# A change to a kernel

A Trainium2 kernel in raw Bass. Each change is traced through the code before it is run; then its result is given, and at the end why.

## The inputs

From the reference program:

~~~python
kernel_name = 'mk_lm_tower_d2_tok_ids256_r4_970864'
~~~

The reference program's inputs, by name, type and shape:

~~~text
x: int32 [32, 128]
fside_1S_w_gate: float32 [1, 128]
L0_tok_emb_table: float32 [250001, 64]
L0_tok_fourier_table: float32 [250001, 64]
L0_tok_visit_table: float32 [250001, 24]
L0_tok_w_proj: float32 [64, 88]
L0_tok_b_gate: float32 [1]
L0_ffn_hl_w: float32 [4, 16, 64]
L0_ffn_hl_b: float32 [4, 16]
L0_ffn_wq: float32 [4, 4, 16, 16]
L0_ffn_wk: float32 [4, 16, 16]
L0_ffn_wv: float32 [4, 16, 16]
L0_ffn_gate_w: float32 [4, 4, 64]
L0_ffn_gate_b: float32 [4, 4]
L0_ffn_ln_g: float32 [16]
L0_ffn_ln_b: float32 [16]
L0_ffn_fc1_w: float32 [16, 16]
L0_ffn_fc1_b: float32 [16]
L0_ffn_fc2_w: float32 [16, 16]
L0_ffn_fc2_b: float32 [16]
L0_ffn_fnorm_g: float32 [16]
L0_ffn_fnorm_b: float32 [16]
L0_ffn_fgate_w: float32 [4, 64]
L1_attn_Wk: float32 [64, 64]
L1_attn_Wv: float32 [64, 64]
L1_attn_Wr: float32 [64, 64]
L1_attn_Wo: float32 [64, 64]
L1_attn_Wk_ffn: float32 [64, 256]
L1_attn_Wv_ffn: float32 [256, 64]
L1_attn_Wr_ffn: float32 [64, 64]
L1_attn_g1: float32 [64]
L1_attn_b1: float32 [64]
L1_attn_g2: float32 [64]
L1_attn_b2: float32 [64]
L1_attn_spatial_decay: float32 [64]
L1_attn_spatial_first: float32 [64]
L1_ffn_W1: float32 [64, 256]
L1_ffn_b1: float32 [256]
L1_ffn_Wg: float32 [256, 8]
L1_ffn_bg: float32 [8]
L1_ffn_Wd: float32 [8, 256, 64]
L1_ffn_bd: float32 [8, 64]
~~~

## The kernel

This version passes the check below. Parts that the changes do not touch are left out, as marked.

~~~python
from contextlib import ExitStack
import concourse.bass as bass
from concourse import mybir
ALU = mybir.AluOpType
ACT = mybir.ActivationFunctionType
AX = mybir.AxisListType
F32 = mybir.dt.float32
F16 = mybir.dt.float16
F32R = mybir.dt.float32r
BF16 = mybir.dt.bfloat16
I32 = mybir.dt.int32
U32 = mybir.dt.uint32
P = 128
C = 64
NH = 4
NE = 4
D = C // NH
BANK = 512
LN_EPS = 1e-5
FFN_EPS = 1e-8
FSCALE = 64.0
MASKED = -1e30
NEG = -1e38
MAX_GATE = 0.2
BLEND = 0.8
def tower(nc, a, out, stop_after=4):
    B, S = a["x"].shape
    NT = B
    NP = NT // 2
    T = B * S
    TP = T // 2
    NQ = TP // BANK
    assert S == P and NT % 8 == 0
    EMB = a["L0_tok_emb_table"].shape[1]
    FOUR = a["L0_tok_fourier_table"].shape[1]
    VIS = a["L0_tok_visit_table"].shape[1]
    GEO = FOUR + VIS
    ITEMS = a["L0_tok_emb_table"].shape[0]
    HID = a["L1_ffn_W1"].shape[1]
    EX = a["L1_ffn_Wd"].shape[0]
    GT = 8
    GROUPS = [(g * GT, (g + 1) * GT) for g in range(NT // GT)]
    NG = len(GROUPS)
    STORES = [(0, NP), (NP, NP + GT), (NP + GT, NT - 2), (NT - 2, NT)]
    ctx = ExitStack()
    with ctx:
        def sb(name, shape, dt=F32):
            return ctx.enter_context(nc.sbuf_tensor(name, shape, dt))
        sems = {}
        def sem(name):
            if name not in sems:
                sems[name] = ctx.enter_context(nc.semaphore(name))
            return sems[name]
        ident = sb("ident", [P, P])
        ident2 = sb("ident2", [P, C])
        ident16 = sb("ident16", [P, P], F16)
        x_int = sb("x_int", [NT, P], I32)
        x_f = sb("x_f", [NT, P])
        idx = sb("idx", [P, NT], U32)
        idf = sb("idf", [P, NT])
        valid = sb("valid", [P, NT])
        gate_w = sb("gate_w", [P, EMB + C])
        gate_b = sb("gate_b", [P, 1])
        wproj = sb("wproj", [C, GEO])
        wprojT = sb("wprojT", [GEO, C])
        R1 = sb("R1", [P, 8192])
        R2 = sb("R2", [P, 8192])
        R3 = sb("R3", [P, 8192])
        gate_in = R3[:, 0:NT * P].rearrange("p (t c) -> p t c", t=NT)
        geo_raw = [x[:, 0:NP * GEO].rearrange("p (t c) -> p t c", t=NP) for x in (R2, R1[:, T + T // 2:])]
        geoT = R3[0:GEO, 6144:7168].rearrange("p (z n) -> p z n", z=2)
        glogit = sb("glogit", [P, NT])
        gate = sb("gate", [P, NT])
        h = sb("h", [P, NT, C])
        xc = sb("xc", [P, NT, C])
        sq = sb("sq", [P, NT, C])
        fn = sb("fn", [P, NT, C])
        prod = sq[:, :, :].rearrange("p (t z) c -> p t (z c)", z=2)
        st = [sb(f"st{i}", [P, 8, NT]) for i in range(2)]
        stD = sb("stD", [P, 8, NT * NH])
        F4 = sb("F4", [P, NT, 4 * C], F16)
        F_hi = F4[:, :, C:2 * C]
        F_lo = F4[:, :, 2 * C:3 * C]
        ps = ctx.enter_context(nc.psum_tensor("ps", [P, 8, BANK], F32))
        A_hl = R1[:, 0:T // 2].bitcast(F16)
        M_hh = R1[:, T // 2:T].bitcast(F16)
        M_ll = R1[:, T:T + T // 2].bitcast(F16)
        e32 = R2[:, 0:4096].rearrange("p (u n) -> p u n", u=4)
        eh = R2[:, 4096:6144].bitcast(F16).rearrange("p (u n) -> p u n", u=4)
        el = R2[:, 6144:8192].bitcast(F16).rearrange("p (u n) -> p u n", u=4)
        attT = R3[:, 0:T]
        racc = sb("racc", [P, NT, 4])
        zero16 = sb("zero16", [P, P], F16)
        act_warm = sb("act_warm", [P, 2])
        ident_bf = sb("ident_bf", [P, P], BF16)
        masked = sb("masked", [P, NH, P], BF16)
        own_rows = sb("own_rows", [P, 2 * NH])
        own_head = sb("own_head", [P, NH])
        WCOL = {"hl": 0, "wq0": 128, "wq1": 320, "wq2": 512, "wq3": 704, "wk": 896, "wv": 1088, "fc1": 1216,
                "fc2": 1344, "fg": 1472, "gate0": 1600, "gate1": 1728}
        wn = R3[:, 4096:4096 + 1856]
        WT = sb("WT", [P, 14 * P + 40])
        wT_hl = WT[:, 0:P]
        wT_q = [[WT[:, (1 + 2 * e + par) * P:(2 + 2 * e + par) * P] for par in range(2)] for e in range(NE)]
        wT_k = [WT[:, (9 + par) * P:(10 + par) * P] for par in range(2)]
        wT_v = WT[:, 11 * P:12 * P]
        wT_fc1 = WT[:, 12 * P:13 * P]
        wT_fc2 = WT[:, 13 * P:14 * P]
        wT_fg = WT[:, 14 * P:14 * P + 2 * NH]
        wT_gate = [WT[:, 14 * P + 8 + 16 * c:14 * P + 24 + 16 * c] for c in range(2)]
        cols = sb("cols", [P, 17])
        HL_B, FC1_B, G1, B1, G2, B2, DECAY, FIRST, HID_B, W_COL, U_COL = [*range(9), 10, 11]
        LN_G, LN_B, FC2_B, FG_COL, FB_COL = range(12, 17)
        rows = sb("rows", [P, 8, C])
        FN_G, FN_B, GATE_B, EX_B = range(4)
        sx = sb("sx", [P, NT, C])
        kept = sb("kept", [P, NT, C])
# ... lines 118 to 122 left out
        PT = R1[:, 4096:8192].rearrange("p (z e n) -> p z e n", z=2, e=NE)
        O4 = R2[:, 0:4 * NH * C].rearrange("p (t n) -> p t n", t=4)
        mixed4 = R2[:, 1024:1280].rearrange("p (t c) -> p t c", t=4)
        KZ = sb("KZ", [P, 2, 2 * BANK], F32R)
# ... lines 127 to 146 left out
        WK, WV, WR, WO, WRF = range(5)
# ... lines 148 to 160 left out
        coef = sb("coef", [P, NT, EX])
        tmp8 = sb("tmp8", [P, NT, EX])
        rank = sb("rank", [P, EX])
        coefT = sb("coefT", [P, 2 * P])
        xp = R3[:, 2 * TP:3 * TP].rearrange("p (t c) -> p t c", c=C)
        block = ctx.enter_context(nc.Block())
        def bc(ap, n):
            return ap.unsqueeze(2).broadcast_to(tuple(ap.shape) + (n,))
        def row(ap, t):
            return ap.unsqueeze(1).broadcast_to((ap.shape[0], t, ap.shape[1]))
        class Chain:
            def __init__(self, eng, name):
                self.eng, self.sem, self.n = eng, sem(name), 0
            def __call__(self, ins):
                self.n += 1
                ins.then_inc(self.sem, 1)
                self.eng.wait_ge(self.sem, self.n)
        NORMS = ("ln2", "mix", "hx", "ln3", "ln5", "ln6")
        TURNS = ("x", "fx", "fo", "x4", "x5", "x6")
        def nth(name):
            return NG + NORMS.index(name) + 1
        def nth_half(name, half):
            return NG + 2 * NORMS.index(name) + half + 1
        def turned(name, q):
            return TURNS.index(name) * NQ + q + 1
        def turned_out(name, q):
            return TURNS.index(name) * (NQ // 2) + q // 2 + 1
        def refined_rstd(dve, ch, s):
            ch(dve.reciprocal(s[:, 2, :], s[:, 5, :]))
            ch(dve.tensor_tensor(s[:, 6, :], s[:, 2, :], s[:, 2, :], ALU.mult))
            ch(dve.tensor_tensor(s[:, 6, :], s[:, 6, :], s[:, 4, :], ALU.mult))
            ch(dve.tensor_scalar(s[:, 6, :], s[:, 6, :], -0.5, 1.5, ALU.mult, ALU.add))
            ch(dve.tensor_tensor(s[:, 2, :], s[:, 2, :], s[:, 6, :], ALU.mult))
        def scaled(dve, dst, x, r, w, name):
            n = x.shape[1]
            for half in (slice(0, n // 2), slice(n // 2, n)):
                dve.tensor_tensor(dst[:, half, :], x[:, half, :], bc(r[:, half], w), ALU.mult).then_inc(sem(name), 1)
        def layer_norm_stats(dve, ch, name, x, s, eps=LN_EPS, w=C, arrives=None):
            xcv = xc[:, :, :].rearrange("p t (n d) -> p (t n) d", d=w)
            sqv = sq[:, :, :].rearrange("p t (n d) -> p (t n) d", d=w)
            if arrives is None:
                last = dve.tensor_reduce(s[:, 0, :], x, AX.X, ALU.add)
            else:
                for q in range(NQ):
                    part = slice(q * x.shape[1] // NQ, (q + 1) * x.shape[1] // NQ)
                    dve.wait_ge(sem(arrives), q + 1)
                    last = dve.tensor_reduce(s[:, 0, part], x[:, part, :], AX.X, ALU.add)
            ch(last)
            ch(dve.tensor_scalar(s[:, 1, :], s[:, 0, :], 1.0 / w, None, ALU.mult))
            groups = x.shape[1]
            halves = [slice(0, groups // 2), slice(groups // 2, groups)]
            for half in halves:
                dve.tensor_tensor(xcv[:, half, :], x[:, half, :], bc(s[:, 1, half], w), ALU.subtract)\
                    .then_inc(sem("ln_centred"), 1)
            for i, half in enumerate(halves):
                dve.wait_ge(sem("ln_squared"), nth_half(name, i))
                last = dve.tensor_reduce(s[:, 3, half], sqv[:, half, :], AX.X, ALU.add)
                ch(last)
            dve.tensor_scalar(s[:, 4, :], s[:, 3, :], 1.0 / w, eps, ALU.mult, ALU.add).then_inc(sem("ln_var"), 1)
            dve.wait_ge(sem("ln_root"), nth(name))
            dve.wait_ge(sem("ln_var"), nth(name))
            refined_rstd(dve, ch, s)
            return xcv
        def ln_act(act, name, s):
            act.activation(act_warm[:, 1:2], act_warm[:, 0:1], ACT.Sqrt)
            for i in range(2):
                ts = slice(i * NT // 2, (i + 1) * NT // 2)
                act.wait_ge(sem("ln_centred"), nth_half(name, i))
                act.activation(sq[:, ts, :], xc[:, ts, :], ACT.Square).then_inc(sem("ln_squared"), 1)
            act.wait_ge(sem("ln_var"), nth(name))
            act.activation(s[:, 5, :], s[:, 4, :], ACT.Sqrt).then_inc(sem("ln_root"), 1)
        HALF = T // 2
        SLOT = HALF // 2
        STEPS = 2 * NT
        U = 4
        SEGMENTS = [(0, 0, 3), (0, 3, STEPS // U), (1, 0, STEPS // U)]
        BEFORE = [(0, 1), (2, 3), ()]
        def iterations(eng, it0, it1, body):
            if it1 - it0 == 1:
                body(it0)
            elif it1 - it0 > 1:
                with eng.Fori(it0, it1) as it:
                    body(it)
        SPLITS = [(A_hl, C), (M_hh, 0), (M_ll, 2 * C)]
        FG = [(m, q) for q in range(NT // 8) for m in range(3)]
        def fg_range(g):
            return GROUPS[g][0] * 3 // GT, GROUPS[g][1] * 3 // GT
        def fT_out(eng, g):
            m, q = FG[g]
            eng.wait_ge(sem("fT_done"), g + 1)
            dst = SPLITS[m][0][:, q * 1024:(q + 1) * 1024]
            src = ps[:, 4 + g % 4, :].bitcast(F16)
            name = f"fT_out{g % 2}"
            if g % 2:
                eng.tensor_copy(dst, src).then_inc(sem(name), 1)
            else:
                eng.activation(dst, src, ACT.Copy).then_inc(sem(name), 1)
        def geo_act(act, g):
            act.wait_ge(sem("geo_transposed"), g + 1)
            if g >= 2:
                act.wait_ge(sem("geo_projected"), g - 1)
            act.activation(geoT[:, g % 2, :], ps[0:GEO, 4 + g % 2, :], ACT.Copy).then_inc(sem("geoT_ready"), 1)
        def geo_dve(dve, g):
            ts = slice(4 * g, 4 * g + 4)
            dve.wait_ge(sem("geo_projected"), g + 1)
            dve.tensor_tensor(gate_in[:, ts, EMB:], ps[:, 6 + g % 2, 0:4 * C].rearrange("p (t c) -> p t c", t=4),
                              bc(valid[:, ts], C), ALU.mult).then_inc(sem("geo_taken"), 1)
        def tokens_act(act, g):
            ts, s = slice(*GROUPS[g]), st[0]
            for i in range(ts.start // 4, ts.stop // 4):
                geo_act(act, i)
            act.wait_ge(sem("glogit_ready"), g + 1)
            act.activation(gate[:, ts], glogit[:, ts], ACT.Exp, scale=-1.0).then_inc(sem("gate_exp"), 1)
            act.activation(act_warm[:, 1:2], act_warm[:, 0:1], ACT.Sqrt)
            act.wait_ge(sem("ln_centred"), g + 1)
            act.activation(sq[:, ts, :], xc[:, ts, :], ACT.Square).then_inc(sem("ln_squared"), 1)
            act.wait_ge(sem("ln_var"), g + 1)
            act.activation(s[:, 5:8:2, ts], s[:, 4:8:2, ts], ACT.Sqrt).then_inc(sem("ln_root"), 1)
            act.wait_ge(sem("f_ready"), g + 1)
            act.activation(F4[:, ts, 0:C], fn[:, ts, :], ACT.Copy, scale=FSCALE).then_inc(sem("f_doubled"), 1)
            act.wait_ge(sem("f_split"), g + 1)
            act.activation(F4[:, ts, 3 * C:], F_lo[:, ts, :], ACT.Copy).then_inc(sem("f_doubled"), 1)
            for i in range(*fg_range(g)):
                if i % 2 == 0:
                    fT_out(act, i)
        def tokens_dve(dve, ch, g):
            ts, s = slice(*GROUPS[g]), st[0]
            for i in range(ts.start // 4, ts.stop // 4):
                geo_dve(dve, i)
            dve.wait_ge(sem("geo_taken"), ts.stop // 4)
            for i in range(ts.start // GT, ts.stop // GT):
                dve.wait_ge(sem(f"gathered{i}"), 16 * 3 * GT)
            n = ts.stop - ts.start
            ch(dve.tensor_tensor(prod[:, 0:n, :], gate_in[:, ts, :], row(gate_w[:, :], n), ALU.mult))
            ch(dve.tensor_reduce(glogit[:, ts], prod[:, 0:n, :], AX.X, ALU.add))
            dve.tensor_scalar(glogit[:, ts], glogit[:, ts], gate_b[:, :], None, ALU.add).then_inc(sem("glogit_ready"), 1)
            dve.wait_ge(sem("gate_exp"), g + 1)
            ch(dve.tensor_scalar(gate[:, ts], gate[:, ts], 1.0, None, ALU.add))
            ch(dve.reciprocal(gate[:, ts], gate[:, ts]))
            ch(dve.scalar_tensor_tensor(gate[:, ts], gate[:, ts], MAX_GATE, valid[:, ts], ALU.mult, ALU.mult))
            ch(dve.tensor_tensor(xc[:, ts, :], gate_in[:, ts, EMB:], bc(gate[:, ts], C), ALU.mult))
            ch(dve.tensor_tensor(h[:, ts, :], xc[:, ts, :], gate_in[:, ts, 0:EMB], ALU.add))
            ch(dve.tensor_reduce(s[:, 0, ts], h[:, ts, :], AX.X, ALU.add))
            ch(dve.tensor_scalar(s[:, 1, ts], s[:, 0, ts], 1.0 / C, None, ALU.mult))
            dve.tensor_tensor(xc[:, ts, :], h[:, ts, :], bc(s[:, 1, ts], C), ALU.subtract).then_inc(sem("ln_centred"), 1)
            dve.wait_ge(sem("ln_squared"), g + 1)
            ch(dve.tensor_reduce(s[:, 6, ts], sq[:, ts, :], AX.X, ALU.add))
            dve.tensor_scalar(s[:, 4, ts], s[:, 6, ts], 1.0 / C, LN_EPS, ALU.mult, ALU.add).then_inc(sem("ln_var"), 1)
            dve.wait_ge(sem("ln_root"), g + 1)
            refined_rstd(dve, ch, s[:, :, ts])
            ch(dve.tensor_tensor(s[:, 6, ts], s[:, 7, ts], s[:, 2, ts], ALU.mult))
            ch(dve.tensor_scalar(s[:, 6, ts], s[:, 6, ts], 1e-12, None, ALU.max))
            ch(dve.reciprocal(s[:, 6, ts], s[:, 6, ts]))
            ch(dve.tensor_tensor(s[:, 6, ts], s[:, 6, ts], s[:, 2, ts], ALU.mult))
            dve.tensor_tensor(fn[:, ts, :], xc[:, ts, :], bc(s[:, 6, ts], C), ALU.mult).then_inc(sem("f_ready"), 1)
            dve.wait_ge(sem("f_ready"), g + 1)
            ch(dve.tensor_scalar(F_hi[:, ts, :], fn[:, ts, :], FSCALE, None, ALU.mult))
            dve.scalar_tensor_tensor(F_lo[:, ts, :], fn[:, ts, :], FSCALE, F_hi[:, ts, :], ALU.mult, ALU.subtract)\
                .then_inc(sem("f_split"), 1)
            for i in range(*fg_range(g)):
                if i % 2:
                    fT_out(dve, i)
        def tokens_pe(pe, g):
            t0, t1 = GROUPS[g]
            if g:
                pe.wait_ge(sem("fT_out0"), fg_range(g)[0] - fg_range(g)[0] // 2)
                pe.wait_ge(sem("fT_out1"), fg_range(g)[0] // 2)
            if g >= 2:
                pe.wait_ge(sem("exp_done"), SEGMENTS[0][2] * U)
            pe.wait_ge(sem(f"gathered{g}"), 16 * 3 * GT)
            for i in range(t0 // 4, t1 // 4):
                for k in range(4):
                    t = 4 * i + k
                    last = pe.transpose(ps[0:GEO, 4 + i % 2, k * P:(k + 1) * P], geo_raw[t // NP][:, t % NP, :],
                                        ident[:, :])
                last.then_inc(sem("geo_transposed"), 1)
            for i in range(t0 // 4, t1 // 4):
                pe.wait_ge(sem("geoT_ready"), i + 1)
                for k in range(4):
                    last = pe.matmul(ps[:, 6 + i % 2, k * C:(k + 1) * C], geoT[:, i % 2, k * P:(k + 1) * P],
                                     wprojT[:, :], start=True, stop=True)
                last.then_inc(sem("geo_projected"), 1)
            pe.wait_ge(sem("f_split"), g + 1)
            pe.wait_ge(sem("f_doubled"), 2 * g + 2)
            pe.wait_ge(sem("geo_taken"), t1 // 4)
            if g == 0:
                pe.wait_ge(sem("ident_ready"), 2)
            for i in range(*fg_range(g)):
                if i >= 4 + fg_range(g)[0]:
                    pe.wait_ge(sem(f"fT_out{i % 2}"), (i - 4) // 2 + 1)
                m, q = FG[i]
                bank = ps[:, 4 + i % 4, :].bitcast(F16)
                for k in range(GT):
                    last = pe.transpose(bank[:, k * P:(k + 1) * P], F4[:, GT * q + k, SPLITS[m][1]:SPLITS[m][1] + P],
                                        ident16[:, :])
                last.then_inc(sem("fT_done"), 1)
        def turn_weights(pe):
            pe.wait_ge(sem("wn_in"), 16 * WN_LOADS)
            def turn(bank, col, name, n, off=0):
                w = WCOL[name] + off
                return pe.transpose(ps[:, bank, col:col + n], wn[0:n, w:w + P], ident[0:n, 0:n])
            turns = [("hl", 0)] + [(f"wq{e}", C * (1 - par)) for e in range(NE) for par in range(2)]\
                + [("wk", C * (1 - par)) for par in range(2)] + [("wv", 0)]
            for i, (name, off) in enumerate(turns):
                last = turn(i // 4, i % 4 * P, name, P, off)
                if i % 4 == 3:
                    last.then_inc(sem("wT_done"), 1)
            turn(3, 0, "fc1", P)
            turn(3, P, "fc2", P)
            turn(3, 2 * P, "fg", 2 * NH)
            turn(3, 2 * P + 8, "gate0", NH * NE)
            turn(3, 2 * P + 24, "gate1", NH * NE).then_inc(sem("wT_done"), 1)
        def attention_act(act):
            for seg, (half, it0, it1) in enumerate(SEGMENTS):
                base = half * STEPS
                for g in BEFORE[seg]:
                    tokens_act(act, g)
                    if g == 0:
                        for i in range(4):
                            n = min(BANK, 14 * P + 40 - i * BANK)
                            act.wait_ge(sem("wT_done"), i + 1)
                            act.activation(WT[:, i * BANK:i * BANK + n], ps[:, i, 0:n], ACT.Copy)\
                                .then_inc(sem("WT_ready"), 1)
                act.activation(act_warm[:, 1:2], act_warm[:, 0:1], ACT.Exp)
                def exponentials(it):
                    for u in range(U):
                        slot = u % 2
                        s_in = ps[:, 4 + 2 * slot:6 + 2 * slot, :]
                        act.wait_ge(sem("scores_done"), it * U + base + u + 1)
                        if slot == 0:
                            act.activation(eh[:, u, :].rearrange("p (b n) -> p b n", b=2), s_in, ACT.Exp,
                                           scale=1.0 / FSCALE ** 2)
                        act.activation(e32[:, u, :].rearrange("p (b n) -> p b n", b=2), s_in, ACT.Exp,
                                       scale=1.0 / FSCALE ** 2,
                                       accum_out=racc[:, bass.ds(it * (U // 2) + u // 2, 1), 2 * half + slot])\
                            .then_inc(sem("exp_done"), 1)
                iterations(act, it0, it1, exponentials)
                if it1 < STEPS // U:
                    continue
                act.wait_ge(sem("att_done"), half + 1)
                act.activation(attT[:, half * HALF:half * HALF + SLOT].rearrange("p (b n) -> p b n", b=2),
                               ps[:, 0:2, :], ACT.Copy).then_inc(sem("att_out_act"), 1)
            act.activation(act_warm[:, 1:2], act_warm[:, 0:1], ACT.Sqrt)
            for q in range(4):
                ts = slice(q * 8, (q + 1) * 8)
                act.wait_ge(sem("fcm_dve"), q + 1)
                act.activation(sq[:, ts, :], xc[:, ts, :], ACT.Square).then_inc(sem("fcm_act"), 1)
            act.wait_ge(sem("fcm_dve"), 8)
            act.activation(st[1][:, 5, :], st[1][:, 4, :], ACT.Sqrt).then_inc(sem("fcm_act"), 1)
        def attention_dve(dve, ch):
            for seg, (half, it0, it1) in enumerate(SEGMENTS):
                base = half * STEPS
                for g in BEFORE[seg]:
                    tokens_dve(dve, ch, g)
                def split(it):
                    for u in range(U):
                        dve.wait_ge(sem("exp_done"), it * U + base + u + 1)
                        if u % 2 == 1:
                            dve.tensor_copy(eh[:, u, :], e32[:, u, :]).then_inc(sem("eh_done"), 1)
                            dve.wait_ge(sem("eh_done"), it * (U // 2) + base // 2 + u // 2 + 1)
                        dve.tensor_tensor(el[:, u, :], e32[:, u, :], eh[:, u, :], ALU.subtract)\
                            .then_inc(sem("e_split"), 1)
                iterations(dve, it0, it1, split)
                if it1 < STEPS // U:
                    continue
                dve.wait_ge(sem("att_done"), half + 1)
# ... lines 427 to 448 left out
        def attention_pe(pe):
            def scores(half, slot, j):
                for c in range(2):
                    col = half * HALF + slot * SLOT + c * BANK
                    lhs = A_hl[:, bass.ds(j * P, P)]
                    pe.matmul(ps[:, 4 + 2 * slot + c, :], lhs, M_hh[:, col:col + BANK], start=True, stop=False)
                    last = pe.matmul(ps[:, 4 + 2 * slot + c, :], lhs, M_ll[:, col:col + BANK], start=False, stop=True)
                last.then_inc(sem("scores_done"), 1)
            def weigh(slot, u, j):
                for part in (eh, el):
                    for c in range(2):
                        pe.matmul(ps[:, 2 * slot + c, :], F4[:, bass.ds(j, 1), C:3 * C].rearrange("p t c -> p (t c)"),
                                  part[:, u, c * BANK:(c + 1) * BANK], start=False, stop=False, skip_group_check=True)
            for seg, (half, it0, it1) in enumerate(SEGMENTS):
                base = half * STEPS
                for g in BEFORE[seg]:
                    tokens_pe(pe, g)
                    if g == 0:
                        turn_weights(pe)
                n = fg_range(max(g for b in BEFORE[:seg + 1] for g in b))[1]
                pe.wait_ge(sem("fT_out0"), n - n // 2)
                pe.wait_ge(sem("fT_out1"), n // 2)
# ... lines 471 to 473 left out
                if it0 == 0:
                    pe.wait_ge(sem("WT_ready"), 4)
                    for c in range(4):
                        pe.matmul(ps[:, c, :], zero16[:, :], M_hh[:, c * BANK:(c + 1) * BANK], start=True, stop=False,
                                  skip_group_check=True)
                for slot in range(2):
                    scores(half, slot, it0 * (U // 2))
                pe.wait_ge(sem("exp_done"), base + it0 * U + 1)
                scores(half, 0, it0 * (U // 2) + 1)
                def steps(it, last=False):
                    for u in range(U):
                        if u == 0 or not last:
                            pe.wait_ge(sem("exp_done"), it * U + base + u + 2)
                            scores(half, (u + 1) % 2, it * (U // 2) + (u + 3) // 2)
                        pe.wait_ge(sem("e_split"), it * U + base + u + 1)
                        weigh(u % 2, u, it * (U // 2) + u // 2)
                iterations(pe, it0, it1 - 1, steps)
                steps(it1 - 1, last=True)
                if it1 < STEPS // U:
                    continue
                for c in range(4):
                    last = pe.matmul(ps[:, c, :], zero16[:, :], M_hh[:, c * BANK:(c + 1) * BANK], start=False,
                                     stop=True, skip_group_check=True)
                last.then_inc(sem("att_done"), 1)
            pe.wait_ge(sem("att_out_act"), 2)
            pe.wait_ge(sem("att_out_dve"), 2)
            for t in range(NT):
                last = pe.matmul(ps[:, t // 8, t % 8 * C:(t % 8 + 1) * C], attT[:, t * P:(t + 1) * P], ident2[:, :],
                                 start=True, stop=True)
                if t % 8 == 7:
                    last.then_inc(sem("att_token"), 1)
        WN_LOADS, COL_LOADS, ROW_LOADS, WL_LOADS = 2 * (1 + NH * (NE + 4) + 1) + NH, 2 + 8 + 12 + 2 + 5 * P // D, 2 * NH + 2, 10 + 4 + 4 + P // EX
        wn_loads, col_loads, row_loads = [], [], []
        def transpose_pairs(pe, src, first_bank, ready):
            for p in range(NP):
                if p % (NP // 2) == 0:
                    pe.wait_ge(sem(ready), 1 + p // (NP // 2))
                last = pe.transpose(ps[:, first_bank + p // 4, p % 4 * P:(p % 4 + 1) * P],
                                    src[:, 2 * p:2 * p + 2, :].rearrange("p t c -> p (t c)"), ident[:, :])
                if p % 4 == 3:
                    last.then_inc(sem("pairs_turned"), 1)
        def project(pe, w, src, name, first_bank):
            for q in range(NQ):
                pe.matmul(ps[:, first_bank + q, :], w, src[:, q * BANK:(q + 1) * BANK], start=True, stop=True)\
                    .then_inc(sem(name), 1)
        def batches(eng, one):
            for b in range(4):
                one(b, b // 2, b, b, 0)
            with eng.Fori(1, NT // 4 - 1) as it:
                for m in range(4):
                    one(it * 4 + m, it * 2 + m // 2, m, None, it)
            for b in range(NT - 4, NT + 3):
                one(b, b // 2, b % 4, b, b // 4)
        def has(n, lo, hi=NT):
            return n is None or lo <= n < hi
        def grouped(n, m, step):
            return m == step and has(n, 4, NT)
# ... lines 531 to 547 left out
        SXT_BANKS = (7, 4, 5, 6)
        def heads_pool(pool):
# ... lines 550 to 560 left out
            last.then_inc(sem("rank_ready"), 1)
            def stage_sxT(p, first=False):
                if not first:
                    pool.wait_ge(sem("q_done"), p * 2)
                pool.tensor_copy(sxs[:, :], sxT[:, bass.ds(p * P, P)]).then_inc(sem("sxs_ready"), 1)
            def spread_keys(b, par, n):
                if n is None or n >= 2:
                    pool.wait_ge(sem("S_done"), (b - 1) * 4)
                for i, part in enumerate((kh, kl)):
                    last = pool.tensor_tensor(KZ[:, par, i * BANK:(i + 1) * BANK].rearrange("p (n t) -> p n t", t=P),
                                              row(part[:, par * P:(par + 1) * P], NH), bc(own_head[:, :], P), ALU.mult)
                last.then_inc(sem("kz_ready"), 1)
            pool.wait_ge(sem("sxT_ready"), 1)
            stage_sxT(0, True)
            pool.wait_ge(sem("sxT_ready"), NQ)
            pool.wait_ge(sem("masks_ready"), 2)
# ... lines 577 to 602 left out
        def heads_pe(pe):
            transpose_pairs(pe, fn, 0, "ln2_done")
            pe.wait_ge(sem("WT_ready"), 4)
            for q in range(NQ):
                pe.wait_ge(sem(f"pairs_out{q % 2}"), turned_out("x", q))
                pe.matmul(ps[:, SXT_BANKS[q], :], wT_hl, xT[:, q * BANK:(q + 1) * BANK], start=True, stop=True)\
                    .then_inc(sem("sxT_done"), 1)
            pe.wait_ge(sem("masks_ready"), 1)
            def project_k(p):
                pe.wait_ge(sem("sxs_ready"), p + 1)
                for par in range(2):
                    pe.matmul(ps[:, 7, par * P:(par + 1) * P], wT_k[par], sxs[:, :], start=True, stop=True)
                pe.transpose(ps[:, 7, 3 * P:4 * P], sxs[:, :], ident[:, :]).then_inc(sem("k_done"), 1)
            def project_v(p):
                pe.matmul(ps[:, 7, 3 * P:4 * P], sxs[:, :], wT_v, start=True, stop=True).then_inc(sem("v_done"), 1)
            def project_q(b, par):
                for e in range(NE):
                    last = pe.matmul(ps[:, 7, e * P:(e + 1) * P], wT_q[e][par], sxs[:, :], start=True, stop=True)
                last.then_inc(sem("q_done"), 1)
            project_k(0)
# ... lines 623 to 628 left out
            def one(b, p, m, n, it):
                par, z = m % 2, m // 2
                for e in range(NE):
# ... lines 632 to 634 left out
                    if has(n, 0):
# ... lines 636 to 641 left out
                        pe.matmul(ps[:, e, :], ident_bf[:, :], masked[:, :, :].rearrange("p n t -> p (n t)"),
                                  start=False, stop=True).then_inc(sem("S_done"), 1)
                    if e == 3 and par == 1 and has(n, 0, NT - 2):
                        if n is not None and n < 3:
# ... lines 646 to 655 left out
                    if has(n, 1, NT + 1):
                        if n is None or 4 * n + e - 5 > 0:
                            pe.wait_ge(sem("PT_out"), b * 4 + e - 5)
                        for g in range(NH):
                            last = pe.transpose(ps[:, 4 + e % 2, g * P:(g + 1) * P], Pb[:, e, g * P:(g + 1) * P],
                                                ident[:, :])
                        last.then_inc(sem("T_done"), 1)
                    if e == 0:
# ... lines 664 to 670 left out
                    if e == 1:
                        if has(n, 2, NT + 2):
# ... lines 673 to 676 left out
                            for g in range(NH):
                                last = pe.matmul(ps[32 * g:32 * g + 32, 6, :], vs[:, (m // 2 + 1) % 2, par, g, :],
                                                 PT[:, par, :, g * P:(g + 1) * P], start=True, stop=True)
                            last.then_inc(sem("AV_done"), 1)
                    if e == 1 and has(n, 3, NT + 3):
# ... lines 682 to 686 left out
                        for c in range(2):
                            last = pe.transpose(ps[:, 7, c * P:(c + 1) * P], Ost[:, (m + 1) % 2, c * P:(c + 1) * P],
                                                ident[:, :])
                        last.then_inc(sem("OT_done"), 1)
                    if e == 2:
# ... lines 692 to 697 left out
                    if e == 3:
                        if has(n, 2, NT + 2):
                            pe.wait_ge(sem("AT_out"), b - 1)
                            for g in range(NE):
                                last = pe.transpose(ps[:, 6, g * P:(g + 1) * P], ATs[:, g * P:(g + 1) * P], ident[:, :])
                            last.then_inc(sem("ATt_done"), 1)
            batches(pe, one)
# ... lines 705 to 716 left out
            def k_out(p, z, b=None, n=0):
                act.wait_ge(sem("k_done"), p + 1)
                if b is not None:
                    act.wait_ge(sem("kz_ready"), b + 2)
                act.activation(kf, ps[:, 7, 0:2 * P], ACT.Copy)
                act.activation(kh[:, :], ps[:, 7, 0:2 * P], ACT.Copy).then_inc(sem("k_out"), 1)
            def v_out(p, z):
                act.wait_ge(sem("v_done"), p + 1)
                act.activation(vs[:, z, :, :, 0:D].rearrange("p a n d -> p (a n) d"),
                               ps[:, 7, 3 * P:4 * P].rearrange("p (g d) -> p g d", d=D), ACT.Copy)\
                    .then_inc(sem("v_out"), 1)
            def q_out(b, par):
                act.wait_ge(sem("q_done"), b + 1)
                act.activation(qs[:, par, :], ps[:, 7, :], ACT.Copy, scale=float(D) ** 0.5)
                act.activation(qf[:, par, :], ps[C:P, 7, :], ACT.Copy, scale=float(D) ** 0.5).then_inc(sem("q_out"), 1)
# ... lines 732 to 767 left out
        def heads_dve(dve, ch):
# ... lines 769 to 780 left out
            def sx_out(p):
                dve.wait_ge(sem("k_done"), p + 1)
                dve.wait_ge(sem("k_out"), p + 1)
                dve.tensor_scalar(kept[:, bass.ds(p * 2, 2), :].rearrange("p t c -> p (t c)"), ps[:, 7, 3 * P:4 * P],
                                  0.0, None, ALU.not_equal)
                dve.tensor_copy(sx[:, bass.ds(p * 2, 2), :].rearrange("p t c -> p (t c)"), ps[:, 7, 3 * P:4 * P])\
                    .then_inc(sem("sx_out"), 1)
            def k_split(p):
                dve.tensor_tensor(kl, kf, kh[:, :], ALU.subtract).then_inc(sem("kl_ready"), 1)
            def q_split(b, par):
                dve.wait_ge(sem("q_out"), b + 1)
                dve.tensor_tensor(qs[C:P, par, :], qf[:, par, :], qs[C:P, par, :], ALU.subtract)\
                    .then_inc(sem("q_split"), 1)
            def gate_shift(g):
                dve.wait_ge(sem("gl_out"), g * 4 + 4)
                dve.wait_ge(sem("mixing"), g * 5 + 1)
                dve.tensor_tensor(gates4[:, :, :], GL4[:, :, :], row(rows[:, GATE_B, 0:NH * NE], 4), ALU.add).then_inc(sem("gate_step"), 1)
                dve.wait_ge(sem("gate_step"), g * 4 + 1)
                dve.tensor_reduce(gm[:, :], gates, AX.X, ALU.max).then_inc(sem("gate_step"), 1)
                dve.wait_ge(sem("gate_step"), g * 4 + 2)
                dve.tensor_tensor(gates, gates, bc(gm[:, :], NE), ALU.subtract).then_inc(sem("gs_shifted"), 1)
            def gate_weights(g):
                dve.wait_ge(sem("gs_exp"), g + 1)
                dve.tensor_reduce(gm[:, :], gates, AX.X, ALU.add).then_inc(sem("gate_step"), 1)
                dve.wait_ge(sem("gate_step"), g * 4 + 3)
                dve.reciprocal(gm[:, :], gm[:, :]).then_inc(sem("gate_step"), 1)
                dve.wait_ge(sem("gate_step"), g * 4 + 4)
                dve.tensor_tensor(gates, gates, bc(gm[:, :], NE), ALU.mult).then_inc(sem("gs_ready"), 1)
# ... lines 809 to 811 left out
            def one(b, p, m, n, it):
                par, z = m % 2, m // 2
                for e in range(NE):
                    if has(n, 0):
                        dve.wait_ge(sem("S_done"), b * 4 + e + 1)
                        dve.tensor_reduce(negmax[:, e, :], ps[:, e, :].rearrange("p (n t) -> p n t", t=P), AX.X,
                                          ALU.max, negate=True).then_inc(sem("max_done"), 1)
                    if e == 1 and has(n, 0, NT - 1):
                        q_split(b + 1, 1 - par)
# ... lines 821 to 886 left out
            def normalised(name, x, done, arrives=None):
                xcv = layer_norm_stats(dve, ch, name, x, stD, FFN_EPS, D, arrives)
                scaled(dve, xcv, xcv, stD[:, 2, :], D, done)
# ... lines 890 to 923 left out
        def tail_pe(pe):
            transpose_pairs(pe, xc, 0, "fx_ready")
            for q in range(NQ):
                pe.wait_ge(sem(f"pairs_out{q % 2}"), turned_out("fx", q))
                pe.matmul(ps[:, 4 + q, :], wT_fc1, xT[:, q * BANK:(q + 1) * BANK], start=True, stop=True)\
                    .then_inc(sem("fc_done"), 1)
            for q in range(NQ):
                pe.wait_ge(sem("hxT_ready"), q + 1)
                pe.matmul(ps[:, q, :], wT_fc2, hxT[:, q * BANK:(q + 1) * BANK], start=True, stop=True)\
                    .then_inc(sem("fc_done"), 1)
            for p in range(NP):
                if p % 4 == 0:
                    pe.wait_ge(sem("hxT_ready"), NQ + p // 4 + 1)
                for i, part in enumerate((hx2T, xT)):
                    last = pe.matmul(ps[:, 4 + p // 4, p % 4 * P:(p % 4 + 1) * P], part[:, p * P:(p + 1) * P],
                                     ident[:, :], start=i == 0, stop=i == 1)
                if p % 4 == 3:
                    last.then_inc(sem("hx_token"), 1)
            transpose_pairs(pe, xc, 0, "fo_ready")
            for p in range(NP):
                if p % 4 == 0:
                    pe.wait_ge(sem(f"pairs_out{p // 4 % 2}"), turned_out("fo", p // 4))
                last = pe.matmul(ps[:, 4, p * 2 * NH:(p + 1) * 2 * NH], xT[:, p * P:(p + 1) * P], wT_fg,
                                 start=True, stop=True)
            last.then_inc(sem("fg_done"), 1)
        def seq(x):
            return x.rearrange("p (b t) -> p b t", t=P)
# ... lines 951 to 963 left out
        def col(i):
            return cols[:, i:i + 1]
        def banks(first):
            return ps[:, first:first + NQ, :].rearrange("p k n -> p (k n)")
        def recurrent_pool(pool):
            pool.wait_ge(sem("fg_done"), 1)
# ... lines 970 to 1026 left out
        def recurrent_dve(dve, ch):
# ... lines 1028 to 1080 left out
            for q in range(NQ):
                ts = slice(q * GT, (q + 1) * GT)
                dve.wait_ge(sem("o_proj"), q + 1)
                last = dve.tensor_tensor(fn[:, ts, :], fn[:, ts, :], ps[:, q, :].rearrange("p (t c) -> p t c", c=C),
# ... lines 1085 to 1090 left out
            def gated(q):
                c = slice(q * BANK, (q + 1) * BANK)
                dve.wait_ge(sem("srfT_ready"), q + 1)
                dve.wait_ge(sem("ff_proj"), q + 1)
                dve.tensor_tensor(gatedT[:, c], srfT[:, c], ps[:, 4 + q, :], ALU.mult).then_inc(sem("gatedT_ready"), 1)
# ... lines 1096 to 1106 left out
            for q in range(NQ):
                ts = slice(q * GT, (q + 1) * GT)
                dve.wait_ge(sem("gated_T"), q + 1)
                last = dve.tensor_tensor(h[:, ts, :], h[:, ts, :], ps[:, q, :].rearrange("p (t c) -> p t c", c=C), ALU.add)
            ch(last)
        def recurrent_pe(pe):
# ... lines 1113 to 1119 left out
            project(pe, w_bd[:, WR, :], hT, "r_proj", 4)
            for p in range(NP):
                if p % 4 == 0:
                    pe.wait_ge(sem("ysT_ready"), p // 4 + 1)
                last = pe.matmul(ps[:, p // 4, p % 4 * P:(p % 4 + 1) * P], P_prev[:, p * P:(p + 1) * P],
                                 w_bd[:, WO, :], start=True, stop=True)
                if p % 4 == 3:
                    last.then_inc(sem("o_proj"), 1)
            transpose_pairs(pe, xc, 4, "x5_ready")
            def forward(q):
                pe.wait_ge(sem("kk_act"), 2 * q + 2)
                pe.wait_ge(sem("kk_dve"), 2 * q + 2)
                pe.wait_ge(sem("srfT_ready"), q + 1)
                for par in range(2):
                    for k in range(2):
                        last = pe.matmul(ps[par * C:(par + 1) * C, 4 + q, :], w_vf[:, k, :],
                                         hidT[:, 2 * par + k, q * BANK:(q + 1) * BANK], start=k == 0, stop=k == 1)
                last.then_inc(sem("ff_proj"), 1)
            for q in range(NQ):
# ... lines 1139 to 1143 left out
                for i in range(4):
                    if q:
                        pe.wait_ge(sem("kk_dve" if i % 2 else "kk_relu"), 2 * (q - 1) + i // 2 + 1)
                    pe.matmul(ps[:, i, :], w_kf[:, i // 2, i % 2 * P:(i % 2 + 1) * P],
                              hT[:, q * BANK:(q + 1) * BANK], start=True, stop=True).then_inc(sem("kk_proj"), 1)
                if q:
                    forward(q - 1)
            forward(NQ - 1)
            for p in range(NP):
                if p % 4 == 0:
                    pe.wait_ge(sem("gatedT_ready"), p // 4 + 1)
                last = pe.transpose(ps[:, p // 4, p % 4 * P:(p % 4 + 1) * P], gatedT[:, p * P:(p + 1) * P], ident[:, :])
                if p % 4 == 3:
                    last.then_inc(sem("gated_T"), 1)
        HID_BANKS = (4, 5, 6, 7, 0, 1)
# ... lines 1159 to 1171 left out
        def experts_dve(dve, ch):
# ... lines 1173 to 1197 left out
            for t in range(NT):
                if t in (4, 8):
                    half = t // 4 - 1
                    ts = slice(half * NP, (half + 1) * NP)
                    dve.wait_ge(sem("bias_done"), half + 1)
                    dve.tensor_tensor(h[:, ts, :], h[:, ts, :],
# ... lines 1204 to 1213 left out
                ch(dve.tensor_reduce(xp[:, t, :], y.rearrange("p (e c) -> p c e", e=EX), AX.X, ALU.add))
                if t + 1 in [t1 for _, t1 in STORES]:
                    ts = slice(*STORES[[t1 for _, t1 in STORES].index(t + 1)])
                    dve.tensor_tensor(h[:, ts, :], h[:, ts, :], xp[:, ts, :], ALU.add).then_inc(sem("h_done"), 1)
        def experts_pe(pe):
            transpose_pairs(pe, fn, 0, "x6_ready")
            def logits(q):
                pe.wait_ge(sem("hid_ready"), 4 * q + 4)
                if q >= 2:
                    pe.wait_ge(sem("lgT_ready"), q - 1)
                for par in range(2):
                    for k in range(2):
                        last = pe.matmul(ps[32 * par:32 * par + 32, 2 + q % 2, :], w_g[:, k, :],
                                         hidT[:, 2 * par + k, q * BANK:(q + 1) * BANK], start=k == 0, stop=k == 1)
                last.then_inc(sem("lgT_done"), 1)
            for q in range(NQ):
# ... lines 1230 to 1233 left out
                for i in range(4):
                    if 4 * q + i >= 6:
                        pe.wait_ge(sem("hid_ready"), 4 * q + i - 5)
                    pe.matmul(ps[:, HID_BANKS[(4 * q + i) % 6], :], w_1[:, i // 2, i % 2 * P:(i % 2 + 1) * P],
                              hT[:, q * BANK:(q + 1) * BANK], start=True, stop=True).then_inc(sem("hid_proj"), 1)
                if q:
                    logits(q - 1)
            logits(NQ - 1)
            picked = ident[0:C, 0:C].rearrange("p (a e) -> p a e", a=2)[:, :, 0:EX]
            for p in range(NP):
                if p % 4 == 0:
                    pe.wait_ge(sem("lgT_ready"), p // 4 + 1)
                last = pe.matmul(ps[:, 4, p * 2 * EX:(p + 1) * 2 * EX], lgT[:, p * P:(p + 1) * P], picked,
                                 start=True, stop=True)
            last.then_inc(sem("lg_done"), 1)
            for t in range(NT):
                if t == 2:
                    pe.wait_ge(sem("lgT_ready"), NQ)
                if t == 4:
                    pe.wait_ge(sem("coef_ready"), 1)
                    for half in range(2):
                        last = pe.transpose(ps[:, 4, half * P:(half + 1) * P],
                                            coef[:, half * NP:(half + 1) * NP, :].rearrange("p t e -> p (t e)"),
                                            ident[:, :])
                    last.then_inc(sem("coefT_done"), 1)
                if t >= 4:
# ... lines 1260 to 1264 left out
                if t in (4, 8):
# ... lines 1266 to 1269 left out
                    for k in range(2):
                        last = pe.matmul(ps[:, 6 + k, :], coefT[:, half * P:(half + 1) * P],
                                         w_bias[:, k * BANK:(k + 1) * BANK], start=True, stop=True)
                    last.then_inc(sem("bias_done"), 1)
        @block.sync
        def _(sp):
# ... lines 1276 to 1280 left out
            def put(r, c, src):
                n, m = src.shape
                sp.dma_start(wn[r:r + n, c:c + m], src).then_inc(sem("wn_in"), 16)
                wn_loads.append(1)
# ... lines 1285 to 1298 left out
            def vector_col(i, src):
                n = src.shape[0]
                for r in range(0, P, n):
                    sp.dma_start(cols[r:r + n, i:i + 1], src.unsqueeze(1)).then_inc(sem("cols_in"), 16)
                    col_loads.append(1)
            def vector_row(i, src):
                n = src.shape[0]
                for r in range(0, C, n):
                    if i == GATE_B and r:
                        break
                    sp.dma_start(rows[:, i, r:r + n], src.unsqueeze(0).partition_broadcast(P))\
                        .then_inc(sem("rows_in"), 16)
                    row_loads.append(1)
# ... lines 1312 to 1327 left out
            if stop_after >= 3:
                sp.wait_ge(sem("wl_zeroed"), 1)
                L = "L1_attn_"
# ... lines 1331 to 1346 left out
            if stop_after == 4:
                for i, (t0, t1) in enumerate(STORES):
                    sp.wait_ge(sem("h_done"), i + 1)
                    sp.dma_start(out[t0:t1].rearrange("b s c -> s b c"), h[:, t0:t1, :]).then_inc(sem("out_stored"), 16)
                sp.wait_ge(sem("out_stored"), 16 * len(STORES))
            else:
# ... lines 1353 to 1356 left out
        def _(pool):
            ch = Chain(pool, "pool_chain")
            ch(pool.memset(ident[:, :], 0.0))
            ch(pool.memset(ident2[:, :], 0.0))
            pool.affine_select(out=ident[:, :], in_=ident[:, :], compare_op=ALU.not_equal, fill=1.0,
                               base=0, pattern=[[-1, P]], channel_multiplier=1).then_inc(sem("ident_ready"), 1)
            ch(pool.affine_select(out=ident2[:, :], in_=ident2[:, :], compare_op=ALU.not_equal, fill=1.0,
# ... lines 1364 to 1367 left out
            ch(pool.memset(zero16[:, :], 0.0))
            pool.tensor_copy(ident16[:, :], ident[:, :]).then_inc(sem("ident_ready"), 1)
            pool.memset(wn[:, :], 0.0).then_inc(sem("wn_zeroed"), 1)
            pool.wait_ge(sem("idx_ready"), 1)
            for t in range(NT):
                where = bass.IndirectOffsetOnAxis(ap=idx[:, t:t + 1], axis=0)
                for table, dst in (("L0_tok_fourier_table", geo_raw[t // NP][:, t % NP, 0:FOUR]),
                                   ("L0_tok_visit_table", geo_raw[t // NP][:, t % NP, FOUR:GEO]),
                                   ("L0_tok_emb_table", gate_in[:, t, 0:EMB])):
                    pool.indirect_dma_start(out=dst, out_offset=None, in_=a[table], in_offset=where)\
                        .then_inc(sem(f"gathered{t // GT}"), 16)
            ch(pool.tensor_copy(ident_bf[:, :], ident[:, :]))
            ch(pool.memset(masked[:, :, :], 0.0))
            ch(pool.affine_select(out=masked[:, :, :], in_=masked[:, :, :], compare_op=ALU.is_ge, fill=MASKED,
# ... lines 1382 to 1415 left out
        def _(dve):
# ... lines 1417 to 1419 left out
            dve.wait_ge(sem("wprojT_done"), 1)
            dve.tensor_copy(wprojT[:, :], ps[0:GEO, 6, 0:C]).then_inc(sem("wprojT_ready"), 1)
            dve.wait_ge(sem("idT_done"), 1)
            dve.tensor_scalar(idx[:, :], ps[:, 7, 0:NT], 0.0, float(ITEMS - 1), ALU.max, ALU.min)\
# ... lines 1424 to 1444 left out
        def _(pe):
            pe.wait_ge(sem("ident_ready"), 1)
            pe.wait_ge(sem("wproj_in"), 16)
            pe.transpose(ps[0:GEO, 6, 0:C], wproj[:, :], ident[0:C, 0:C]).then_inc(sem("wprojT_done"), 1)
            pe.wait_ge(sem("x_f_ready"), 1)
            pe.transpose(ps[:, 7, 0:NT], x_f[:, :], ident[0:NT, 0:NT]).then_inc(sem("idT_done"), 1)
            pe.wait_ge(sem("idx_ready"), 2)
            pe.wait_ge(sem("wprojT_ready"), 1)
# ... lines 1453 to 1464 left out
def kernel(**inputs):
# ... lines 1466 to 1471 left out
    for name in inputs:
        v = _np.ascontiguousarray(inputs[name])
        arrays[f"in_{name}_dram"] = v
        args[name] = nc.dram_tensor(f"in_{name}_dram", v.shape, _mybir.dt.from_np(v.dtype), kind="ExternalInput").ap()
    shape = inputs["x"].shape + (inputs["L0_tok_emb_table"].shape[1],)
    out = nc.dram_tensor("out_dram", shape, _mybir.dt.float32, kind="ExternalOutput").ap()
# ... lines 1478 to 1481 left out
~~~

## The check

Each version is built for the chip and then run in the instruction-level simulator with its race detector on. The run must end, and the outputs must be finite and agree with the reference within bounds. A version can fail by a data race, a semaphore race, a deadlock, NaN or inf, wrong values, a read of memory that it has not written, or a refusal by the build. The simulator fills memory that was never written with NaN and refuses most reads of bytes that still belong to an earlier tile. The race detector takes semaphore waits and drains, with what follows from them, as order. Queue order serves between TensorE's matmuls and transposes, except in the row-tile case below; on another engine it does not order a compute instruction's write after an earlier compute instruction's read, whatever the distance. It also counts as data races, when nothing orders them, two engines on one PSUM bank and 32-partition quadrant, reads included; two matmuls from different row tiles of one tiling mode into one bank and quadrant; and two Pool instructions in which different Q7 cores both read or both write the same 16 partitions, the cores being counted from each operand's start partition. A wait on an engine's compute instruction covers its earlier compute instructions. Most reads of SBUF or PSUM bytes last written under another tensor's name are refused, padding included.

## Change 1, to the kernel above

~~~diff
--- before.py
+++ after.py
@@ -39,7 +39,7 @@
     HID = a["L1_ffn_W1"].shape[1]
     EX = a["L1_ffn_Wd"].shape[0]
     GT = 8
-    GROUPS = [(g * GT, (g + 1) * GT) for g in range(NT // GT)]
+    GROUPS = [(0, GT), (GT, 2 * GT), (2 * GT, NT)]
     NG = len(GROUPS)
     STORES = [(0, NP), (NP, NP + GT), (NP + GT, NT - 2), (NT - 2, NT)]
     ctx = ExitStack()
@@ -233,8 +233,8 @@
         SLOT = HALF // 2
         STEPS = 2 * NT
         U = 4
-        SEGMENTS = [(0, 0, 3), (0, 3, STEPS // U), (1, 0, STEPS // U)]
-        BEFORE = [(0, 1), (2, 3), ()]
+        SEGMENTS = [(0, 0, 4), (0, 4, STEPS // U), (1, 0, STEPS // U)]
+        BEFORE = [(0, 1), (2,), ()]
         def iterations(eng, it0, it1, body):
             if it1 - it0 == 1:
                 body(it0)
@@ -325,23 +325,28 @@
             if g:
                 pe.wait_ge(sem("fT_out0"), fg_range(g)[0] - fg_range(g)[0] // 2)
                 pe.wait_ge(sem("fT_out1"), fg_range(g)[0] // 2)
-            if g >= 2:
+            if g == 2:
                 pe.wait_ge(sem("exp_done"), SEGMENTS[0][2] * U)
-            pe.wait_ge(sem(f"gathered{g}"), 16 * 3 * GT)
-            for i in range(t0 // 4, t1 // 4):
-                for k in range(4):
-                    t = 4 * i + k
-                    last = pe.transpose(ps[0:GEO, 4 + i % 2, k * P:(k + 1) * P], geo_raw[t // NP][:, t % NP, :],
-                                        ident[:, :])
-                last.then_inc(sem("geo_transposed"), 1)
-            for i in range(t0 // 4, t1 // 4):
-                pe.wait_ge(sem("geoT_ready"), i + 1)
-                for k in range(4):
-                    last = pe.matmul(ps[:, 6 + i % 2, k * C:(k + 1) * C], geoT[:, i % 2, k * P:(k + 1) * P],
-                                     wprojT[:, :], start=True, stop=True)
-                last.then_inc(sem("geo_projected"), 1)
-            pe.wait_ge(sem("f_split"), g + 1)
-            pe.wait_ge(sem("f_doubled"), 2 * g + 2)
+            first = t0 // 4
+            for i in range(first, t1 // 4 + 1):
+                if i < t1 // 4:
+                    if i % (GT // 4) == 0:
+                        pe.wait_ge(sem(f"gathered{4 * i // GT}"), 16 * 3 * GT)
+                    if i >= first + 2:
+                        pe.wait_ge(sem("geoT_ready"), i - 1)
+                    for k in range(4):
+                        t = 4 * i + k
+                        last = pe.transpose(ps[0:GEO, 4 + i % 2, k * P:(k + 1) * P], geo_raw[t // NP][:, t % NP, :],
+                                            ident[:, :])
+                    last.then_inc(sem("geo_transposed"), 1)
+                if i > first:
+                    pe.wait_ge(sem("geoT_ready"), i)
+                    if i >= first + 3:
+                        pe.wait_ge(sem("geo_taken"), i - 2)
+                    for k in range(4):
+                        last = pe.matmul(ps[:, 6 + (i - 1) % 2, k * C:(k + 1) * C],
+                                         geoT[:, (i - 1) % 2, k * P:(k + 1) * P], wprojT[:, :], start=True, stop=True)
+                    last.then_inc(sem("geo_projected"), 1)
             pe.wait_ge(sem("geo_taken"), t1 // 4)
             if g == 0:
                 pe.wait_ge(sem("ident_ready"), 2)
~~~

### Trace

1. The hunks, in order.
- `GROUPS`: four groups of 8 tiles become (0,8), (8,16), (16,32), so `NG` goes from 4 to 3.
- `SEGMENTS`/`BEFORE`: the first attention segment goes from 3 to 4 iterations, and `BEFORE` becomes `[(0, 1), (2,), ()]`.
- `tokens_pe`: `g >= 2` becomes `g == 2`. Two geo loops become one skewed loop over PSUM banks 4 to 7 and `geoT`, with waits on `gathered`, `geoT_ready` and `geo_taken`. The removed lines also include the waits on `f_split` and `f_doubled`.

2. Sizes. The four-quarter code (`q * 8` for q in 0..3 over `NT`) and `R1` of 8192 give NT=32, T=4096, NP=16, NQ=4, STEPS=64, STEPS//U=16. `fg_range` gives 0..3, 3..6 and 6..12, which covers all 12 entries of `FG`. In group 2, `prod[:, 0:16, :]` is exactly the 16 rows of the `sq` view (32×64 = 16×128). The new group fits.

3. Do the normalisation counts still agree? Token groups use `g + 1` on `ln_centred`, `ln_squared`, `ln_var` and `ln_root`, ending at 3. `nth("ln2")` is NG+1 = 4, and `nth_half` starts at NG+1 = 4. Both follow `NG`, so the printed uses stay consistent. Any literal in left-out lines is not visible.

4. Segment boundary. Segment 0 now runs its 0..3: `exp_done` reaches 16 and the scores use j 0..7. Columns of half 0 span 2048, tiles 0..15, which groups 0 and 1 supply. PE then waits for `exp_done` >= `SEGMENTS[0][2] * U` = 16 before group 2 uses banks 4 to 7. ACT and DVE iterate over the same `SEGMENTS`, and `last=True` still issues the u=0 score, which is the sixteenth of the segment. The counts agree.

5. Skewed loop, group 0: first=0, i=0,1,2.
- i=0: wait `gathered0` >= 384, transposes into bank 4, `geo_transposed`=1.
- i=1: transposes into bank 5, then wait `geoT_ready` >= 1 and project `geoT[0]` into bank 6.
- i=2: only projects `geoT[1]` into bank 7 after `geoT_ready` >= 2.

Group 1: first=2, i=2..4. `gathered1` is awaited at i=2 since 2%2==0. Banks 4/5 are free by the opening `fT_out` waits of 2 and 1.

6. Skewed loop, group 2: first=4, i=4..8.
- i=6: wait `gathered3`, wait `geoT_ready` >= 5 (ACT has read bank 4 for i=4), transpose into bank 4, then project 5 into bank 7.
- i=7: `geoT_ready` >= 6, transpose into bank 5; then `geoT_ready` >= 7 and `geo_taken` >= 5, project 6 into bank 6, whose earlier contents (index 4) DVE has taken.
- i=8: `geo_taken` >= 6, project 7 into bank 7.

Can this lock? ACT's `geo_act(6)` waits `geo_projected` >= 5, which PE supplied at i=5. DVE's `geo_dve(4)` needs only `geo_projected` >= 5. No cycle appears. `geoT` reuse is covered by the same ACT wait.

7. The later bank reuse in group 2: i=10 waits `fT_out0` >= 4 (indices 0,2,4,6) and i=11 waits `fT_out1` >= 4 (1,3,5,7). Those cover banks 4+10%4=6 and 7, last filled at 6 and 7. Closed.

8. Now the removed waits. What orders the F transposes after their producer? They read `F4[:, GT * q + k, SPLITS[m][1]:SPLITS[m][1] + P]`. The writers are:
- ACT, `F4[:, ts, 0:C]` and `F4[:, ts, 3 * C:]`, each incrementing `f_doubled`;
- DVE, `F_hi` through `ch`, and `F_lo`, which increments `f_split`.

After the change PE waits before the transposes only for `geo_taken` >= t1//4 and, in group 0, `ident_ready` >= 2.

9. Can `geo_taken` stand in? It is incremented by `geo_dve`, at the start of `tokens_dve`. After it DVE still computes gate logits, waits `gate_exp`, forms `h`, waits `ln_squared` and `ln_root`, writes `fn`, and only then writes `F_hi` and `F_lo`. A wait on an earlier DVE instruction covers none of these later ones. `geoT_ready` likewise comes from ACT before its F4 copies. `ident_ready` comes from Pool before that work.

10. Could the opening `fT_out` waits help? In group 0 they are absent. In group 1 they count outputs 0..2, which belong to group 0's transposes. No printed edge goes from `f_split` or `f_doubled` to PE; the architecture page of the Trainium skill says engines run in parallel and synchronise only by semaphores. Nor does any edge go from these transposes to the F4 writes: ACT and DVE wait for `fT_done` only after writing their F4 parts.

11. First trip in numbers: group 0, i=0, m=0, q=0, k=0 reads `F4[:, 0, 64:192]`, the hi and lo parts of tile 0. DVE writes those columns with no order in either direction. Index 1 reads columns 0:128, also written by ACT; index 2 reads 128:256. The pair is unordered whatever the timing.

12. The value consequence: PE will normally arrive far ahead of the writers, so it also reads F4 before its first write, and NaN could pass through the transposes. That is a second symptom of the same missing edge. Initialisation of F4 in left-out lines cannot be ruled out, and it would not order the later F4 writes against the PE read.

13. Weighing. The regrouping, segment counts and skewed bank reuse close on the printed waits. The F4 accesses of PE against DVE and ACT remain unordered on every schedule. An unwritten read or NaN is possible as the first report, but it depends on timing and on unseen initialisation. The forecast is a data race on `F4`, in group 0's first transposes.

Verdict before the run: it fails with a data race (chance of passing: 3 in 100).

### Result

The version produced NaN or inf.

~~~text
NonfiniteError: ps has 131072 nan elements, 100%
~~~

## Trying a fix

Steps 8 to 12 found it: without the `f_split` and `f_doubled` waits, PE transposes unwritten `F4`. The 131072 elements of `ps`, 128 × 1024, fit one F16 bank read by `fT_out`; a two-bank F32 score read has the same size. Both waits return before the transposes.

~~~diff
--- before.py
+++ after.py
@@ -348,4 +348,6 @@
                                          geoT[:, (i - 1) % 2, k * P:(k + 1) * P], wprojT[:, :], start=True, stop=True)
                     last.then_inc(sem("geo_projected"), 1)
+            pe.wait_ge(sem("f_split"), g + 1)
+            pe.wait_ge(sem("f_doubled"), 2 * g + 2)
             pe.wait_ge(sem("geo_taken"), t1 // 4)
             if g == 0:
~~~

DVE raises `f_split` once and ACT raises `f_doubled` twice per group, so `g + 1` and `2 * g + 2` cover every `F4` write, also for the 16-tile group. Both follow the geo projections, which PE has already issued, so no cycle arises. The skewed loop's bank and `geoT` reuse closes on printed waits. The remaining risk is a left-out line that assumes four groups or a three-iteration first segment; a pass is likely. Chance of passing: 88 in 100.

The patched version passed the check.

The run confirms that the two restored waits suffice; the patched version was not run on a chip. They cure the fault and keep the regrouping, the four-iteration segment and the skewed loop. What goes is PE's passage to the `F4` transposes before the splits are written, an overlap that was the fault. The waits could equally stand directly before the transpose loop. No run tested the other hunks one by one.

## Why change 1 failed

The deciding rule, from the architecture page of the Trainium skill, is that engines run in parallel and synchronise only through semaphores. Before the change, `f_split` >= g + 1 and `f_doubled` >= 2g + 2 protected these transposes, covering all four column blocks of `F4`. A chip would be harmed too: PE would transpose stale or arbitrary SBUF bytes.

The trace in hindsight. Steps 8 to 12 reached the cause; the ranking failed in step 13. Step 12 wrote that PE "will normally arrive far ahead of the writers". Step 13 then treated NaN as merely possible: "it depends on timing and on unseen initialisation".

Following group 0 further would have corrected this. After `geo_taken` reaches 2, DVE has two passes over the group's rows of `prod`, several statistics and three round trips to ACT before `F_hi`, while PE has only the `ident_ready` wait, which Pool meets before the gathers. An absence of order was taken as the whole forecast, though the printed order of work made the early read all but certain.

The message does not report a race; that `F4` is also unordered rests on the code. The counts in steps 4 to 7 stand on recounting, and the patched version passed with those hunks unaltered.

To carry over. When a change drops semaphore waits that stood before a consumer, list each dropped wait with the buffer it guarded, and look for another wait that still orders the read after the write. Where there is none, check whether the consumer's first trip comes before the buffer's first write, since in this simulator that can show as NaN.
